# A change to a kernel

A Trainium2 kernel in Tile. Each change is traced through the code before it is run; then its result is given, and at the end why.

## The inputs

The reference program's inputs, by name, type and shape:

~~~text
L0_attn_x: float32 [4, 512, 128]
L0_attn_in_proj_w: float32 [512, 128]
L0_attn_in_proj_b: float32 [512]
L0_attn_conv_w: float32 [256, 1, 4]
L0_attn_conv_b: float32 [256]
L0_attn_dt_w: float32 [256, 256]
L0_attn_dt_b: float32 [256]
L0_attn_A_log: float32 [256, 16]
L0_attn_B_w: float32 [16, 256]
L0_attn_B_b: float32 [16]
L0_attn_C_w: float32 [16, 256]
L0_attn_C_b: float32 [16]
L0_attn_D: float32 [256]
L0_attn_out_w: float32 [128, 256]
L0_attn_out_b: float32 [128]
L0_ffn_gate_w: float32 [128, 8]
L0_ffn_gate_b: float32 [8]
L0_ffn_w1: float32 [8, 128, 512]
L0_ffn_b1: float32 [8, 512]
L0_ffn_w2: float32 [8, 512, 128]
L0_ffn_b2: float32 [8, 128]
L1_attn_w_qkv: float32 [128, 384]
L1_attn_w_proj: float32 [128, 128]
L1_attn_b_proj: float32 [128]
L1_attn_ln_gamma: float32 [128]
L1_attn_ln_beta: float32 [128]
L1_ffn_gate_w: float32 [8, 128]
L1_ffn_w1: float32 [8, 128, 704]
L1_ffn_w2: float32 [8, 704, 128]
L1_ffn_w3: float32 [8, 128, 704]
L2_attn_w_in: float32 [384, 128]
L2_attn_w_out: float32 [128, 128]
L2_attn_ln_gamma: float32 [128]
L2_attn_ln_beta: float32 [128]
L2_ffn_gate_w: float32 [128, 8]
L2_ffn_w1: float32 [8, 128, 64]
L2_ffn_b1: float32 [8, 64]
L2_ffn_w2: float32 [8, 64, 128]
L2_ffn_b2: float32 [8, 128]
L3_attn_qkv_w: float32 [384, 128]
L3_attn_qkv_b: float32 [384]
L3_attn_out_w: float32 [128, 128]
L3_attn_out_b: float32 [128]
L3_ffn_Wg: float32 [128, 16]
L3_ffn_W1: float32 [16, 128, 256]
L3_ffn_b1: float32 [16, 256]
L3_ffn_W2: float32 [16, 256, 128]
L3_ffn_b2: float32 [16, 128]
~~~

## The kernel

This version passes the check below. Parts that the changes do not touch are left out, as marked.

~~~python
import math
from contextlib import ExitStack, contextmanager
import concourse.bass as bass
import concourse.tile as tile
import ml_dtypes
import numpy as np
from concourse import mybir
from concourse._compat import with_exitstack
F32 = mybir.dt.float32
BF16 = mybir.dt.bfloat16
I32 = mybir.dt.int32
AF = mybir.ActivationFunctionType
ALU = mybir.AluOpType
AX = mybir.AxisListType
PSUM = bass.MemoryType.PSUM
DRAM = bass.MemoryType.DRAM
P = 128
B, L, D = 4, 512, 128
N = B * L
NC = N // P
EPS = 1e-5
NEG = -1e10
H, HD = 16, 8
NG = H // 4
QSCALE = 1.0 / math.sqrt(HD)
SUM = HD
PARTS, FAR, SHIFT = 6, 6 * HD, 60
# ... lines 28 to 33 stand in the diff
SLOTS = E3 * CAP3
NSC = SLOTS // P
_COLS = {}
_at = 0
for _name, _n in (
    ("in_b", 4), ("conv_w", 2 * KCONV), ("conv_b", 2), ("dt_b", 2), ("A_log", 2 * STATE), ("D", 2),
    ("B_b", 1), ("C_b", 1), ("b1_0", E0 * 4), ("b1_2", E2 // 2), ("b1_3", E3 * 2), ("b2_3", E3), ("q_b", 1), ("k_b", 1),
):
    _COLS[_name] = (_at, _n)
    _at += _n
NCOLS = _at
_ROWS = {n: i for i, n in enumerate(("out_b0", "b_proj1", "gamma1", "beta1", "gamma2", "beta2", "v_b3", "out_b3", "gate_b0"))}
_CST = {}
_at = 0
for _name, _n in (
    ("ident", P), ("rot", P), ("tri", P), ("tri8", 64), ("tri4", 16),
    ("iota", E3), ("ysel", P),
):
# ... lines 52 to 57 stand in the diff
    def put(name, v):
        at, n = _CST[name]
        c[:, at : at + n] = v
    i = np.arange(P)
    put("ident", np.eye(P))
    rot = np.zeros((P, P))
    for d in range(0, P, 2):
        rot[d + 1, d] = -1.0
        rot[d, d + 1] = 1.0
    put("rot", rot)
    put("tri", i[None, :] < i[:, None])
    for name, e in (("tri8", 8), ("tri4", 4)):
        k = np.arange(e)
# ... lines 71 to 76 stand in the diff
    kb = np.zeros((P, L), f)
    qb = np.zeros((P, NG, 2, L), f)
    pos = np.arange(L)
    for j in range(2):
        kb[64 * j + SHIFT : 64 * j + SHIFT + 3] = 1.0
        for b in range(L // P):
            r = 64 * j + FAR + 3 * b
            inside = pos // P == b
            kb[r] = inside
# ... lines 86 to 88 left out
            for g in range(NG):
                for m in range(2):
                    slope = 0.5 ** (4 * g + 2 * m + j)
                    qb[r, g, m] = sign * slope * (pos // P - b) * P
                    qb[r + 1, g, m] = sign * slope * (pos % P)
                    qb[r + 2, g, m] = -sign * slope
    dist = -np.abs(i[:, None] - i[None, :])
    diag = dist[:, None, :] * (0.5 ** np.arange(H))[None, :, None]
    mask = np.where(i[None, :] <= i[:, None], 0.0, NEG)
    b = np.concatenate([np.eye(P)[:, None], mask[:, None], diag], axis=1).astype(ml_dtypes.bfloat16)
    sel2 = np.zeros((PARTS, E2, E2, FF2), f)
# ... lines 100 to 106 stand in the diff
    out = {"x": a["L0_attn_x"].reshape(N, D)}
    def t(x):
        return np.ascontiguousarray(x)
    def chunked(x, n):
        return t(x.reshape(n, P, -1).transpose(1, 0, 2))
    cols = np.zeros((P, NCOLS), f)
    def put(name, v):
        at, n = _COLS[name]
        cols[: v.shape[0], at : at + n] = v.reshape(v.shape[0], n)
# ... lines 116 to 133 left out
    rows = np.zeros((len(_ROWS), D), f)
# ... lines 135 to 145 left out
    bc = np.concatenate([np.repeat(a["L0_attn_B_w"], 8, axis=0), np.repeat(a["L0_attn_C_w"], 8, axis=0)])
    out["m_bc"] = chunked(bc.T, 2)
    out["m_out"] = chunked(a["L0_attn_out_w"].T, 2)
    def attn(i, q, k, v, o):
        out[f"a{i}_qk"] = t(np.stack([q.reshape(D, D).T, k.reshape(D, D).T], axis=1))
        out[f"a{i}_vo"] = t(np.stack([v, o], axis=1))
    w = a["L1_attn_w_qkv"].T.reshape(3, H, HD, D)
    attn(1, w[0], w[1], w[2].reshape(D, D).T, a["L1_attn_w_proj"])
    w = a["L2_attn_w_in"].reshape(3, H, HD, D)
    attn(2, w[0], w[1], w[2].reshape(D, D).T, a["L2_attn_w_out"].T)
# ... lines 156 to 162 stand in the diff
def kernel_body(ctx: ExitStack, tc: tile.TileContext, ap: dict):
    nc = tc.nc
    act, dve, pool, pe = nc.scalar, nc.vector, nc.gpsimd, nc.tensor
    cpool = ctx.enter_context(tc.tile_pool(name="const", bufs=1))
    keep = ctx.enter_context(tc.tile_pool(name="keep", bufs=1))
    small = ctx.enter_context(tc.tile_pool(name="small", bufs=2))
    dram = ctx.enter_context(tc.tile_pool(name="dram", bufs=1, space=DRAM))
# ... lines 170 to 172 left out
    def bank(tag="bank"):
        tag = tag if psum["split"] else "bank"
        return psum["one"].tile([P, 512], F32, tag=tag, name=tag, bufs=psum["bufs"].get(tag, 2))
    @contextmanager
    def banks(name, wides, split=False, **bufs):
        with ExitStack() as st:
            if wides:
                psum["wide"] = st.enter_context(tc.tile_pool(name=f"{name}w", bufs=wides, space=PSUM))
            psum["one"] = st.enter_context(tc.tile_pool(name=f"{name}o", bufs=2, space=PSUM))
# ... lines 182 to 191 left out
    rows = cpool.tile([P, len(_ROWS), D], F32, name="rows")
# ... lines 193 to 198 left out
    eps = cpool.tile([P, 1], F32, name="eps")
    dve.memset(eps, EPS)
    def const(name):
        at, n = _CST[name]
        return cst[:, at : at + n]
    def col(name, i=0):
        at, _ = _COLS[name]
        return cols[:, at + i : at + i + 1]
    def row(name, n=4):
        r = _ROWS[name]
        return rows[:, r : r + 1, :].to_broadcast([P, n, D])
    ident = const("ident")
    sel2 = cpool.tile([PARTS * E2, E2 // 2, P], BF16, name="sel2")
    nc.sync.dma_start(out=sel2, in_=ap["c_sel2"])
    pick2 = cpool.tile([PARTS * E2, 3], F32, name="pick2")
    nc.sync.dma_start(out=pick2, in_=ap["c_pick2"])
    def norm_stats(src):
        st = small.tile([P, NC, 6], F32, tag="ln_st", name="ln_st")
        mv = small.tile([P, NC, 2], F32, tag="ln_mv", name="ln_mv")
        for c in range(NC):
            dve.bn_stats(out=st[:, c, :], in_=src[:, c, :])
            dve.bn_aggr(out=mv[:, c, :], in_=st[:, c, :])
        ve = small.tile([P, NC], F32, tag="ln_ve", name="ln_ve")
        dve.tensor_scalar(ve, mv[:, :, 1], EPS, None, ALU.add)
# ... lines 223 to 231 left out
        return mv, r
    def normalize(dst, src, stats=None, chunks=range(NC)):
        mv, r = stats or norm_stats(src)
        for c in chunks:
            dve.tensor_scalar(dst[:, c, :], src[:, c, :], mv[:, c, 0:1], r[:, c : c + 1], ALU.subtract, ALU.mult)
    def transpose_chunks(dst, src, n, first=0):
        for q in range(first // 4, n // 4):
            pt = bank("py" if q % 2 and n == NC else "bank")
# ... lines 240 to 245 stand in the diff
        transpose_chunks(xnT, s, NC)
        return xnT
    def end_layer(i, s, y):
        act.activation(y, y, AF.Silu)
        half = NC // 2
        out = ap["out"].rearrange("(c p) d -> p c d", p=P) if i == 3 else None
        for h in range(2):
            cs = slice(h * half, (h + 1) * half)
            dve.tensor_tensor(s[:, cs, :], s[:, cs, :], y[:, cs, :], ALU.mult)
            dve.tensor_tensor(x[:, cs, :], x[:, cs, :], s[:, cs, :], ALU.add)
            if i == 3:
                nc.sync.dma_start(out=out[:, cs, :], in_=x[:, cs, :])
    def gate_logits(at, e, xnT):
        pg = bank()
# ... lines 260 to 273 stand in the diff
    def over_sum(dst, v, e, of=None):
        sm = small.tile([P, NC], F32, tag="g_sm", name="g_sm")
        dve.tensor_reduce(sm, v if of is None else of, AX.X, ALU.add)
        dve.reciprocal(sm, sm)
        dve.tensor_tensor(dst, v, bc(sm, e), ALU.mult)
    def top2(v, e, scratch):
        sh = [P, NC, e, e]
        other = v[:, :, None, :].to_broadcast(sh)
        own = v[:, :, :, None].to_broadcast(sh)
        gt, eq = scratch(sh), scratch(sh)
        dve.tensor_tensor(gt, other, own, ALU.is_gt)
        dve.tensor_tensor(eq, other, own, ALU.is_equal)
        tri = const(f"tri{e}").rearrange("p (a b) -> p a b", b=e)[:, None, :, :].to_broadcast(sh)
        dve.tensor_tensor(eq, eq, tri, ALU.mult)
        dve.tensor_tensor(gt, gt, eq, ALU.add)
        sel = small.tile([P, NC, e], F32, tag="t2_sel", name="t2_sel")
        dve.tensor_reduce(sel, gt, AX.X, ALU.add)
        dve.tensor_scalar(sel, sel, 2.0, None, ALU.is_lt)
        return sel
    def weighted_bias(acc, cw, b2, e):
        for q in range(NC // 4):
# ... lines 295 to 301 stand in the diff
                pe.matmul(pa[:, i * P : (i + 1) * P], cwT[:, i * P : (i + 1) * P], b2, start=True, stop=True)
            act.copy(acc[:, 4 * q : 4 * q + 4, :], pa.rearrange("p (c d) -> p c d", d=D))
    def add_weighted(acc, py, cw, tb, e, first=False):
        for i in range(4):
            c = 4 * tb + i
            src = py[:, i * P : (i + 1) * P]
            if first:
                dve.tensor_scalar(acc[:, c, :], src, cw[:, c, e : e + 1], None, ALU.mult)
            else:
                dve.scalar_tensor_tensor(acc[:, c, :], src, cw[:, c, e : e + 1], acc[:, c, :], ALU.mult, ALU.add)
    def moe0_gate(xnT, scratch):
        lg, pv = gate_logits(0, E0, xnT)
# ... lines 314 to 316 left out
        sel = top2(lg, E0, scratch)
        ex = exp_shifted(lg, E0)
        dve.tensor_tensor(ex, ex, sel, ALU.mult)
        cw = small.tile([P, NC, E0], F32, tag="cw", name="cw")
        over_sum(cw, ex, E0)
        yield cw
    class Experts:
        def __init__(self, fp, xnT, cw, acc):
            self.fp, self.xnT, self.cw, self.acc = fp, xnT, cw, acc
            self.steps = [(e, tb) for e in range(E0) for tb in range(4)]
            self.w, self.h = {}, {}
        def load(self, e):
            if e < E0 and e not in self.w:
                w1 = self.fp.tile([P, FF0], F32, tag="w1", name="w1")
                nc.sync.dma_start(out=w1, in_=ap["f0_w1"][e])
                w2 = self.fp.tile([P, 4, D], F32, tag="w2", name="w2")
                nc.sync.dma_start(out=w2, in_=ap["f0_w2"][e].rearrange("(f p) d -> p f d", p=P))
                self.w[e] = (w1, w2)
# ... lines 335 to 345 left out
        def output(self, k):
            e, tb = self.steps[k]
            h, w2 = self.h.pop(k), self.w[e][1]
            py = bank("py")
            for i in range(4):
                cs = slice(i * P, (i + 1) * P)
                for f in range(4):
                    pe.matmul(py[:, cs], h[:, f, cs], w2[:, f, :], start=(f == 0), stop=(f == 3))
            return lambda: add_weighted(self.acc, py, self.cw, tb, e)
    def layer0(ctx0, mp, fp, s_out, acc):
# ... lines 356 to 370 left out
        xnT = keep.tile([P, N], F32, name="xnT")
        at, n = _COLS["A_log"]
# ... lines 373 to 415 left out
            w1 = mp.tile([P, L], F32, tag="w1", name="w1")
# ... lines 417 to 440 left out
        st = [{} for _ in tiles]
        last = len(tiles)
# ... lines 443 to 459 left out
                dve.tensor_tensor(dBx, batch[tiles[n][0]]["B"], st[n][1], ALU.mult)
# ... lines 461 to 480 left out
        def back(b):
            po = bank()
            for i in range(4):
                cs = slice(i * P, (i + 1) * P)
                for o in range(2):
                    pe.matmul(po[:, cs], batch[b][f"yz{o}"][:, cs], w_out[:, o, :], start=(o == 0), stop=(o == 1))
            return lambda: dve.tensor_tensor(
                s_out[:, 4 * b : 4 * b + 4, :], po.rearrange("p (c d) -> p c d", d=D), row("out_b0"), ALU.add
            )
# ... lines 490 to 504 left out
        engines = {mybir.EngineType.PE, mybir.EngineType.Activation, mybir.EngineType.DVE, mybir.EngineType.Pool}
        with tc.manual_schedule(engines=engines | {mybir.EngineType.SP}):
# ... lines 507 to 527 left out
            for n in range(LEAD + AHEAD):
                fetch(n, 0, AHEAD)
                if n == LEAD - 1:
                    cw = next(gate)
# ... lines 532 to 535 left out
            ex = Experts(fp, xnT, cw, acc)
            ex.load(0)
            drive(0)
            for n in range(last):
# ... lines 540 to 553 left out
                if n % 8 == 1:
                    experts(n // 4)
                    if r == 9 and b + 1 < B:
                        after(0, silus, b + 1)
                    after(0, exp_ln)
                if r == 10 and b:
                    after(0, lambda b: after(3, back(b)), b - 1)
                fetch(n + LEAD + AHEAD, 0, AHEAD)
                fetch(n + AHEAD, 1, AHEAD + 1)
                decay(n + LEAD + 1)
                drive(n + 1)
                scan(n)
                if n % 4 == 3 and n > 3:
                    sum_states(n // 4 - 1)
                while later.get(n):
                    fn, args = later[n].pop(0)
                    fn(*args)
            sum_states(last // 4 - 1)
            while any(later.values()):
                now += 1
                while later.get(now):
# ... lines 575 to 581 stand in the diff
        nc.sync.dma_start(out=wvo, in_=ap[f"a{i}_vo"])
        causal = i == 1
        kinds = ("q", "k")
        if i == 2:
            kinds = ("q", "k", "qr", "kr")
            rope = lp.tile([P, 2, L], F32, name="rope")
            nc.sync.dma_start(out=rope, in_=ap["c_rope"])
# ... lines 589 to 596 left out
        last = len(groups)
        st = [{} for _ in groups]
        outs = {}
        def pair(lhs, rhs, n, m, blk, lo, hi, rows, own):
            ps = wide()
            cs = slice(blk * P, (blk + 1) * P)
# ... lines 603 to 610 left out
        def values(b):
            vt = vaug[b % 2]
            pv = bank()
            for c in range(4):
                cs = slice(b * L + c * P, b * L + (c + 1) * P)
# ... lines 616 to 623 left out
        def split(t, d, b):
# ... lines 625 to 627 left out
            tt(t, t, d[:, :, 0, :], ALU.subtract)
            yield
            cp(d[:, :, 1, :], t)
            tt(d[:, 0, 2, :], t[:, 0, :], d[:, 0, 1, :], ALU.subtract)
            tt(d[:, 1, 3, :], t[:, 1, :], d[:, 1, 1, :], ALU.subtract)
            cp(d[:, 0, 3:5, :], d[:, 0, 0:1, :].to_broadcast([P, 2, L]))
            cp(d[:, 1, 2:6:3, :], d[:, 1, 0:1, :].to_broadcast([P, 2, L]))
            yield
            cp(d[:, 0, 5, :], d[:, 0, 1, :])
# ... lines 637 to 642 stand in the diff
                pe.matmul(w[:, m, :], wqk[:, m, :], xnT[:, ts], start=True, stop=True)
            t = lp.tile([P, 2, L], F32, tag="qk", name="qk")
            if i == 3:
                act.activation(t[:, 0, :], w[:, 0, :], AF.Identity, bias=qbs, scale=QSCALE)
                act.activation(t[:, 1, :], w[:, 1, :], AF.Identity, bias=col("k_b"))
            else:
                act.activation(t[:, 0, :], w[:, 0, :], AF.Identity, scale=QSCALE)
                act.copy(t[:, 1, :], w[:, 1, :])
# ... lines 651 to 654 left out
            if i == 2:
# ... lines 656 to 664 left out
                parts.append((r, lp.tile([P, 2, PARTS, L], BF16, tag="rparts", name="rparts")))
# ... lines 666 to 708 left out
            rows = lp.tile([12, L], BF16, tag="rows", name="rows", bufs=2)
# ... lines 710 to 720 left out
                s[kc] = lp.tile([P, 4, L], F32, tag="at", name="at", bufs=3)
# ... lines 722 to 743 left out
        def finish(n):
# ... lines 745 to 749 left out
            pt = bank()
# ... lines 751 to 765 left out
            o = outs.pop(b)
            oT = lp.tile([P, L], F32, tag="oT", name="oT")
            transpose_chunks(oT, o, 4)
            yield 1
            pp = bank()
            for c in range(4):
                pe.matmul(pp[:, c * P : (c + 1) * P], oT[:, c * P : (c + 1) * P], wvo[:, 1, :], start=True, stop=True)
            ppv = pp.rearrange("p (c d) -> p c d", d=D)
            sb = s_io[:, 4 * b : 4 * b + 4, :]
# ... lines 775 to 780 stand in the diff
            engines |= {mybir.EngineType.Pool, mybir.EngineType.SP}
        ahead, lead = {1: (8, 12), 2: (0, 8), 3: (7, 11)}[i]
        jobs = []
        free, went = [None], [False]
        def aside():
            free[0] = next(beside, None)
        def slot(k, second=False):
            bank_left = True
            for job in sorted(jobs, key=lambda j: j[0]):
                if job[0] <= k and bank_left:
                    got = next(job[1], None)
                    if got is None:
                        jobs.remove(job)
# ... lines 794 to 799 stand in the diff
                i == 2 or not second or not was
            ):
                aside()
                went[0] = True
        def begins(k):
            n, r = divmod(k + lead, 4)
            if r == 0 and n < last and (n % NG or n == 0):
                spread(n)
            if r == 2 and n < last and n % NG == 0 and n:
# ... lines 809 to 811 left out
        def step(k):
            begins(k)
            f = k + ahead
            for m in range(2):
                if f < 4 * last:
                    first_pass(f // 4, f % 4, m)
                if m == 1 and k > 0:
                    apply((k - 1) // 4, (k - 1) % 4)
                    if k % 4 == 0:
                        jobs.append([k + 1, finish(k // 4 - 1)])
                if k >= 0:
                    probabilities(k // 4, k % 4, m)
                if m == 0:
                    slot(k)
            if i != 2 and f % 4 == 3 and f < 4 * last:
                stages = shift(f // 4)
                next(stages)
# ... lines 829 to 834 stand in the diff
            for k in range(-lead, -ahead):
                begins(k)
            for k in range(-ahead, 4 * last):
                step(k)
            apply(last - 1, 3)
            jobs.append([k, finish(last - 1)])
            while jobs:
                k += 1
                slot(k)
            for _ in beside:
                pass
    def post_norm(i, s):
        normalize(s, s)
        for q in range(4):
# ... lines 849 to 892 stand in the diff
        w2 = fp.tile([P, E2 // 2, D], F32, name="w2")
        nc.sync.dma_start(out=w2, in_=ap["f2_w2"].rearrange("(g e) h d -> (e h) g d", e=2))
        b2 = fp.tile([PARTS * E2, D], BF16, name="b2")
        left = fp.tile([PARTS * E2, D], F32, name="left")
        for k in range(PARTS):
            nc.sync.dma_start(out=left[k * E2 : (k + 1) * E2, :], in_=ap["f2_b2"])
        yield
        part = fp.tile([PARTS * E2, D], BF16, name="part")
        dve.memset(b2, 0.0)
        for k in range(3):
            dve.tensor_copy(part, left)
# ... lines 904 to 909 stand in the diff
        ex = exp_shifted(lg, E2)
        yield
        over_sum(ex, ex, E2)
        yield
        both = fp.tile([P, 2, NC, E2, E2], F32, tag="h", name="t2")
        halves = [both[:, k] for k in range(2)]
        sel = top2(ex, E2, lambda sh: halves.pop())
        yield
        dve.tensor_tensor(ex, ex, sel, ALU.mult)
        tw = small.tile([P, NC], F32, tag="tw", name="tw")
        dve.tensor_reduce(tw, ex, AX.X, ALU.add)
        cw = small.tile([P, NC, E2], F32, tag="cw", name="cw")
# ... lines 922 to 930 left out
        for tb in range(4):
            ts = slice(tb * L, (tb + 1) * L)
            pt = psum["one"].tile([P, 2 * L], BF16, tag="bank", name="bank", bufs=psum["bufs"]["bank"])
            rows = PARTS * E2
            for i in range(4):
                pe.transpose(
                    pt[:rows, i * P : (i + 1) * P], cw6[:, 4 * tb + i].rearrange("p s e -> p (s e)"), ident_bf
                )
            cwT = fp.tile([rows, L], BF16, tag="cwT", name="cwT")
            dve.tensor_copy(cwT, pt[:rows, :L])
            yield
            h = fp.tile([P, E2 // 2, L], F32, tag="h", name="h")
            phs = [wide() for _ in range(2)]
            for g in range(E2 // 2):
                wg = w1[:, 2 * g : 2 * g + 2, :].rearrange("p e h -> p (e h)")
# ... lines 946 to 952 stand in the diff
                pe.matmul(pw, sel2[:, g, :], cwT, start=True, stop=True)
                dve.tensor_tensor(h[:, g, :], h[:, g, :], pw, ALU.mult)
                if g % 2:
                    yield
            for i in range(4):
                cs = slice(i * P, (i + 1) * P)
                py = bank()
                pe.matmul(py[:, :D], cwT[:, cs], b2, start=True, stop=False)
                for g in range(E2 // 2):
                    pe.matmul(py[:, :D], h[:, g, cs], w2[:, g, :], start=False, stop=g == E2 // 2 - 1)
                dve.tensor_copy(acc[:, 4 * tb + i, :], py[:, :D])
                yield
    def moe3(rp, xn, xnT, y):
        xbuf = dram.tile([SLOTS, D], F32, name="xbuf")
        obuf = dram.tile([SLOTS, D], F32, name="obuf")
        zero = rp.tile([P, D], F32, name="zero")
        pool.memset(zero, 0.0)
        nc.sync.dma_start(
            out=xbuf.rearrange("(c p) d -> p c d", p=P), in_=zero[:, None, :].to_broadcast([P, NSC, D])
        )
        lg, pv = gate_logits(E0 + E1 + E2, E3, xnT)
        act.copy(lg, pv)
        ex = exp_shifted(lg, E3)
        over_sum(ex, ex, E3)
        ve = rp.tile([P, 2, NC], F32, name="ve")
        dve.tensor_reduce(ve[:, 0, :], ex, AX.X, ALU.max)
        dve.tensor_tensor(ex, ex, bc(ve[:, 0, :], E3), ALU.is_equal)
        dve.tensor_tensor(ex, ex, const("iota")[:, None, :].to_broadcast([P, NC, E3]), ALU.mult)
        dve.tensor_reduce(ve[:, 1, :], ex, AX.X, ALU.min)
        dve.tensor_scalar(ve[:, 1, :], ve[:, 1, :], float(E3), None, ALU.add)
        pt = bank()
# ... lines 984 to 994 left out
        for _ in range(4):
            yield "free"
        yield
        rk = rp.tile([P, NC, 3], F32, name="rk")
# ... lines 999 to 1038 left out
        def load(e):
            if e < E3:
                w1 = rp.tile([P, FF3], F32, tag="w1", name="w1", bufs=2)
                nc.sync.dma_start(out=w1, in_=ap["f3_w1"][e])
                w2 = rp.tile([P, 2, D], F32, tag="w2", name="w2", bufs=3)
                nc.sync.dma_start(out=w2, in_=ap["f3_w2"][e].rearrange("(f p) d -> p f d", p=P))
                w[e] = (w1, w2)
        load(0)
        for _ in range(4):
# ... lines 1048 to 1075 left out
            xb = rp.tile([P, 2, CAP3], F32, tag="xb", name="xb", bufs=3)
# ... lines 1077 to 1089 left out
        def output(e):
            xb, _ = hid.pop(e)
            py = bank()
            for f in range(2):
                pe.matmul(py[:, :CAP3], w[e][1][:, f, :], xb[:, f, :], start=(f == 0), stop=(f == 1))
            dve.tensor_scalar(oT[:, e * CAP3 : (e + 1) * CAP3], py[:, :CAP3], 0.5, col("b2_3", e), ALU.mult, ALU.add)
# ... lines 1096 to 1112 left out
        for c in range(NC):
            pool.indirect_dma_start(
                out=y[:, c, :], out_offset=None, in_=obuf[:, :], in_offset=at_slot(c),
                bounds_check=SLOTS - 1, oob_is_err=False,
            )
    s = keep.tile([P, NC, D], F32, name="s")
    acc = keep.tile([P, NC, D], F32, name="acc")
    with banks("l0", 0, True, bank=3, py=1, dBx=2, B=1, y=1):
        with tc.tile_pool(name="moe0", bufs=2) as fp, tc.tile_pool(name="mamba", bufs=1) as mp:
# ... lines 1122 to 1124 left out
    with banks("l1", 3, True, bank=1, py=1), tc.tile_pool(name="heads", bufs=1) as hp:
        vaug = [hp.tile([P, 4, H, 32], F32, name=f"vaug{n}") for n in range(2)]
        def blocks(p, kind):
            return [[p.tile([P, L], BF16, name=f"{kind}{g}{m}") for m in range(2)] for g in range(NG)]
        pads = {k: blocks(hp, k) for k in ("q", "k")}
        for t in (*vaug, *(t for g in pads["q"] for t in g)):
            pool.memset(t, 0.0)
        for g in pads["k"]:
            for t in g:
                nc.sync.dma_start(out=t, in_=ap["c_kb"])
        def sum_column(v):
            for t in vaug:
# ... lines 1137 to 1153 stand in the diff
        xnT = begin_layer(s)
        with tc.tile_pool(name="attn3", bufs=1) as lp, tc.tile_pool(name="moe3", bufs=1) as rp:
            attention(3, lp, xnT, pads, vaug, s, moe3(rp, s, xnT, acc))
        end_layer(3, s, acc)
def kernel(**inputs):
    import concourse.bacc as bacc
    from concourse.bass_utils import run_bass_kernel_spmd
    arrays = _layout({k: np.asarray(v) for k, v in inputs.items()}) | _constants()
# ... lines 1162 to 1172 left out
~~~

## The check

Each version is built for the chip and then run in the instruction-level simulator with its race detector on. The run must end, and the outputs must be finite and agree with the reference within bounds. A version can fail by a data race, a semaphore race, a deadlock, NaN or inf, wrong values, a read of memory that it has not written, or a refusal by the build. The simulator fills memory that was never written with NaN and refuses most reads of bytes that still belong to an earlier tile. Tile gives a tile its slot at its first write; tiles of one tag take their slots in the order in which the code first writes them, while other ready work may be reordered; a deadlock over slots is found when the kernel is built.

## Change 1, to the kernel above

~~~diff
--- before.py
+++ after.py
@@ -28,6 +28,9 @@
 INNER, STATE, KCONV = 256, 16, 4
 E0, FF0 = 8, 512
 E1, FF1 = 4, 704
+NF1 = (FF1 + P - 1) // P
+SLOT1 = 256
+TILES1 = (2 * N - E1) // SLOT1 + E1
 E2, FF2 = 8, 64
 E3, FF3 = 16, 256
 CAP3 = math.ceil(1.25 * N / E3)
@@ -52,6 +55,12 @@
     _CST[_name] = (_at, _n)
     _at += _n
 NCST = _at
+_RT = {}
+_at = 0
+for _name, _n in (("before", P), ("ones", P), ("tile", TILES1), ("full", N // SLOT1), ("carry", E1 * NC)):
+    _RT[_name] = (_at, _n)
+    _at += _n
+NRT = _at
 def _constants():
     f = np.float32
     c = np.zeros((P, NCST), f)
@@ -71,6 +80,13 @@
         put(name, (k[None, :] < k[:, None]).reshape(1, -1))
     put("iota", np.arange(E3)[None, :] - E3)
     put("ysel", (np.arange(32)[None, None, :] == 8 * np.arange(4)[None, :, None] + i[:, None, None] % 8).reshape(P, P))
+    route = np.zeros((P, NRT), f)
+    for name, v in (
+        ("before", i[:, None] < i[None, :]), ("ones", 1.0), ("tile", np.arange(TILES1)),
+        ("full", SLOT1 * np.arange(N // SLOT1)), ("carry", np.tile(np.arange(NC) > 0, E1)),
+    ):
+        at, n = _RT[name]
+        route[:, at : at + n] = v
     th = np.repeat(f(1000.0) ** (f(-2.0) * np.arange(1, HD // 2 + 1, dtype=f) / f(HD)), 2).astype(f)
     args = np.arange(1, L + 1, dtype=f)[:, None] * th[None, :]
     rope = np.stack([np.tile(fn(args.astype(np.float64)).T, (H, 1)) for fn in (np.cos, np.sin)], axis=1).astype(f)
@@ -100,7 +116,7 @@
     sel2[:3] = np.eye(E2)[None, :, :, None]
     pick2 = np.repeat(np.eye(3, dtype=f)[[0, 1, 0, 2, 1, 0]], E2, axis=0)
     bf = ml_dtypes.bfloat16
-    return {"c_main": c, "c_rope": rope, "c_kb": kb.astype(bf), "c_qb": qb.astype(bf), "c_own": b, "c_pick2": pick2,
+    return {"c_main": c, "c_rope": rope, "c_kb": kb.astype(bf), "c_qb": qb.astype(bf), "c_own": b, "c_pick2": pick2, "c_route": route,
             "c_sel2": sel2.reshape(PARTS * E2, E2 // 2, P).astype(bf)}
 def _layout(a):
     f = np.float32
@@ -156,7 +172,11 @@
     attn(3, qkv3[:, 0], qkv3[:, 1], qkv3[:, 2].reshape(D, D).T, a["L3_attn_out_w"].T)
     for i, w1, w2 in ((0, "w1", "w2"), (1, "w1", "w2"), (2, "w1", "w2"), (3, "W1", "W2")):
         out[f"f{i}_w1"], out[f"f{i}_w2"] = a[f"L{i}_ffn_{w1}"], a[f"L{i}_ffn_{w2}"]
-    out["f1_w3"] = a["L1_ffn_w3"]
+    pad = NF1 * P - FF1
+    w1, w3 = (np.pad(out.pop("f1_w1") if n == "w1" else a["L1_ffn_w3"], ((0, 0), (0, 0), (0, pad))) for n in ("w1", "w3"))
+    w2 = np.pad(out.pop("f1_w2"), ((0, 0), (0, pad), (0, 0))).reshape(-1, NF1, P, D).transpose(0, 2, 1, 3)
+    w13 = np.stack([w.reshape(-1, D, NF1, P) for w in (w1, w3)], axis=3)
+    out["f1_w"] = t(np.concatenate([w13.reshape(-1, D, 2 * NF1 * P), w2.reshape(-1, P, NF1 * D)], axis=2).reshape(-1, 3 * NF1 * P))
     out["f0_b2"], out["f2_b2"] = a["L0_ffn_b2"], a["L2_ffn_b2"]
     return out
 @with_exitstack
@@ -240,6 +260,47 @@
             for i in range(4):
                 pe.transpose(pt[:, i * P : (i + 1) * P], src[:, 4 * q + i, :], ident)
             (act.copy if q % 2 else dve.tensor_copy)(dst[:, q * 512 : (q + 1) * 512], pt)
+    table = [None]
+    def use_exp():
+        if table[0] != "exp":
+            act.preload_act_table_set("natural_log_exp_and_others")
+            table[0] = "exp"
+    class Work:
+        def __init__(self):
+            self.queue = []
+        def add(self, key, stages):
+            self.queue.append((key, stages))
+        def step(self):
+            while self.queue:
+                got = next(self.queue[0][1], None)
+                if got is not None:
+                    return got
+                self.queue.pop(0)
+        def need(self, key):
+            while any(k == key for k, _ in self.queue):
+                self.step()
+    work = Work()
+    def rows_norm(dst, src):
+        st = small.tile([P, 4, 6], F32, tag="r_st", name="r_st")
+        mv = small.tile([P, 4, 2], F32, tag="r_mv", name="r_mv")
+        for c in range(4):
+            dve.bn_stats(out=st[:, c, :], in_=src[:, c, :])
+            dve.bn_aggr(out=mv[:, c, :], in_=st[:, c, :])
+        ve = small.tile([P, 4], F32, tag="r_ve", name="r_ve")
+        dve.tensor_scalar(ve, mv[:, :, 1], EPS, None, ALU.add)
+        r = small.tile([P, 4], F32, tag="r_r", name="r_r")
+        use_exp()
+        act.activation(r, ve, AF.Ln)
+        act.activation(r, r, AF.Exp, scale=-0.5)
+        yield 0
+        t = small.tile([P, 4], F32, tag="r_t", name="r_t")
+        dve.tensor_tensor(t, r, r, ALU.mult)
+        dve.tensor_tensor(t, t, ve, ALU.mult)
+        dve.tensor_scalar(t, t, -0.5, 1.5, ALU.mult, ALU.add)
+        dve.tensor_tensor(r, r, t, ALU.mult)
+        for c in range(4):
+            dve.tensor_scalar(dst[:, c, :], src[:, c, :], mv[:, c, 0:1], r[:, c : c + 1], ALU.subtract, ALU.mult)
+        yield 0
     def begin_layer(s):
         normalize(s, x)
         xnT = keep.tile([P, N], F32, name="xnT")
@@ -260,14 +321,14 @@
         pv = pg[:, : NC * e].rearrange("p (c e) -> p c e", e=e)
         for c in range(NC):
             pe.matmul(pv[:, c, :], xnT[:, c * P : (c + 1) * P], gates[:, at : at + e], start=True, stop=True)
-        lg = small.tile([P, NC, e], F32, tag=f"lg{e}", name=f"lg{e}")
+        lg = small.tile([P, NC, e], F32, tag=f"lg{e}", name=f"lg{e}", bufs=1)
         return lg, pv
     def bc(v, e):
         return v[:, :, None].to_broadcast([P, NC, e])
     def exp_shifted(lg, e):
         mx = small.tile([P, NC], F32, tag="g_mx", name="g_mx")
         dve.tensor_reduce(mx, lg, AX.X, ALU.max)
-        ex = small.tile([P, NC, e], F32, tag=f"g_ex{e}", name=f"g_ex{e}")
+        ex = small.tile([P, NC, e], F32, tag=f"g_ex{e}", name=f"g_ex{e}", bufs=1)
         dve.tensor_tensor(ex, lg, bc(mx, e), ALU.subtract)
         act.activation(ex, ex, AF.Exp)
         return ex
@@ -295,7 +356,7 @@
             pt = bank()
             for i in range(4):
                 pe.transpose(pt[:e, i * P : (i + 1) * P], cw[:, 4 * q + i, :], ident)
-            cwT = small.tile([e, 512], F32, tag="cwT", name="cwT")
+            cwT = small.tile([e, 512], F32, tag="cwT", name="cwT", bufs=1)
             act.copy(cwT, pt[:e, :])
             pa = bank()
             for i in range(4):
@@ -575,7 +636,7 @@
                     fn, args = later[now].pop(0)
                     fn(*args)
             back(B - 1)()
-    def attention(i, lp, xnT, pads, vaug, s_io, beside=iter(())):
+    def attention(i, lp, xnT, pads, vaug, s_io, beside=iter(()), done=lambda b: None):
         wqk = lp.tile([P, 2, P], F32, name="wqk")
         nc.sync.dma_start(out=wqk, in_=ap[f"a{i}_qk"])
         wvo = lp.tile([P, 2, D], F32, name="wvo")
@@ -637,6 +698,7 @@
             cp(d[:, 1, 4, :], d[:, 1, 1, :])
             yield
         def project(b):
+            work.need((i - 1, b))
             ts = slice(b * L, (b + 1) * L)
             w = wide()
             for m in range(2):
@@ -775,6 +837,7 @@
             dve.tensor_tensor(sb, ppv, row("out_b3") if i == 3 else sb, ALU.add)
             if i == 1:
                 pool.tensor_tensor(sb, sb, row("b_proj1"), ALU.add)
+            done(b)
             yield 1
         engines = {mybir.EngineType.PE, mybir.EngineType.Activation, mybir.EngineType.DVE}
         if i == 3:
@@ -794,6 +857,8 @@
                     else:
                         job[0] = k + 1
                         bank_left = not got
+            if bank_left and work.step() is not None:
+                return
             was = went[0]
             went[0] = False
             if free[0] == "free" or free[0] == "dve" and not second or free[0] is None and bank_left and (
@@ -829,6 +894,8 @@
                 jobs.append([k + 2, stages])
             slot(k, True)
         with tc.manual_schedule(engines=engines):
+            table[0] = None
+            use_exp()
             for _ in project(0):
                 pass
             aside()
@@ -849,44 +916,212 @@
             cs = slice(4 * q, 4 * q + 4)
             dve.tensor_tensor(s[:, cs, :], s[:, cs, :], row(f"gamma{i}"), ALU.mult)
             pool.tensor_tensor(s[:, cs, :], s[:, cs, :], row(f"beta{i}"), ALU.add)
-    def moe1(fp, xnT, acc):
-        nf = (FF1 + P - 1) // P
-        lg, pv = gate_logits(E0, E1, xnT)
-        act.copy(lg, pv)
-        ex = exp_shifted(lg, E1)
-        over_sum(ex, ex, E1)
-        sel = top2(ex, E1, lambda sh: fp.tile(sh, F32, tag="t2", name="t2"))
-        dve.tensor_tensor(ex, ex, sel, ALU.mult)
-        cw = small.tile([P, NC, E1], F32, tag="cw", name="cw")
-        over_sum(cw, ex, E1)
-        whole = FF1 // P
-        for e in range(E1):
-            w1 = fp.tile([P, FF1], F32, tag="w1", name="w1")
-            nc.sync.dma_start(out=w1, in_=ap["f1_w1"][e])
-            w3 = fp.tile([P, FF1], F32, tag="w3", name="w3")
-            nc.sync.dma_start(out=w3, in_=ap["f1_w3"][e])
-            w2 = fp.tile([P, nf, D], F32, tag="w2", name="w2")
+    def post_rows(i, s, b):
+        sb = s[:, 4 * b : 4 * b + 4, :]
+        yield from rows_norm(sb, sb)
+        dve.tensor_tensor(sb, sb, row(f"gamma{i}"), ALU.mult)
+        pool.tensor_tensor(sb, sb, row(f"beta{i}"), ALU.add)
+        yield 0
+    class Routed:
+        def __init__(self, rp, wp, s, xnT, rows):
+            self.rp, self.wp, self.s, self.xnT, self.rows = rp, wp, s, xnT, rows
+            self.xs = dram.tile([TILES1 * SLOT1, D], F32, name="xs1")
+            self.ys = dram.tile([TILES1 * SLOT1, D], F32, name="ys1")
+            self.w, self.x, self.h = {}, {}, {}
+        def at(self, a, c):
+            return bass.IndirectOffsetOnAxis(ap=self.pos[:, a, c : c + 1], axis=0)
+        def route(self):
+            rp, wp = self.rp, self.wp
+            tab = wp.tile([P, NRT], F32, name="route")
+            nc.sync.dma_start(out=tab, in_=ap["c_route"])
+            def table_of(name):
+                at, n = _RT[name]
+                return tab[:, at : at + n]
+            lg, pv = gate_logits(E0, E1, self.xnT)
+            act.copy(lg, pv)
+            for q in range(4):
+                cs = slice(4 * q, 4 * q + 4)
+                pool.tensor_copy(self.rows[:, cs, :], self.s[:, cs, :])
+            yield "dve"
+            ex = exp_shifted(lg, E1)
+            yield "dve"
+            over_sum(ex, ex, E1)
+            yield "dve"
+            sel = top2(ex, E1, lambda sh: wp.tile(sh, F32, tag="t2", name="t2", bufs=2))
+            yield "dve"
+            dve.tensor_tensor(ex, ex, sel, ALU.mult)
+            cw = small.tile([P, NC, E1], F32, tag="cw", name="cw")
+            over_sum(cw, ex, E1)
+            yield "dve"
+            sv = wp.tile([P, E1 * NC], F32, name="sv")
+            dve.tensor_copy(sv.rearrange("p (e c) -> p e c", e=E1), sel.rearrange("p c e -> p e c"))
+            upto = wp.tile([P, E1 * NC], F32, name="upto")
+            dve.tensor_tensor_scan(upto, table_of("carry"), sv, 0.0, ALU.mult, ALU.add)
+            prev = wp.tile([P, E1 * NC], F32, name="prev")
+            dve.tensor_tensor(prev, upto, sv, ALU.subtract)
+            yield
+            pr = bank()
+            n = E1 * NC
+            pe.matmul(pr[:, :n], table_of("before"), sv, start=True, stop=False)
+            pe.matmul(pr[:, :n], table_of("ones"), prev, start=False, stop=True)
+            last = upto.rearrange("p (e c) -> p e c", e=E1)[:, :, NC - 1]
+            pe.matmul(pr[:, n : n + E1], table_of("ones"), last, start=True, stop=True)
+            rk = wp.tile([P, n + E1], F32, name="rk")
+            dve.tensor_copy(rk, pr[:, : n + E1])
+            yield "dve"
+            nt = N // SLOT1
+            more = wp.tile([P, E1, nt], F32, name="more")
+            dve.tensor_tensor(
+                more, rk[:, n:, None].to_broadcast([P, E1, nt]),
+                table_of("full")[:, None, :].to_broadcast([P, E1, nt]), ALU.is_gt,
+            )
+            tl = wp.tile([P, E1], F32, name="tl")
+            dve.tensor_reduce(tl, more, AX.X, ALU.add)
+            end = wp.tile([P, E1], F32, name="end")
+            dve.tensor_tensor_scan(end, table_of("ones")[:, :E1], tl, 0.0, ALU.mult, ALU.add)
+            base = wp.tile([P, E1], F32, name="base")
+            dve.tensor_tensor(base, end, tl, ALU.subtract)
+            dve.tensor_scalar(base, base, float(SLOT1), 1.0, ALU.mult, ALU.add)
+            yield "dve"
+            pl = wp.tile([P, NC, E1], F32, name="pl")
+            dve.tensor_tensor(
+                pl, rk[:, :n].rearrange("p (e c) -> p c e", e=E1), base[:, None, :].to_broadcast([P, NC, E1]), ALU.add
+            )
+            dve.tensor_tensor(pl, pl, sel, ALU.mult)
+            two = wp.tile([P, 2, NC], F32, name="two")
+            dve.tensor_reduce(two[:, 1, :], pl, AX.X, ALU.max)
+            dve.tensor_reduce(two[:, 0, :], pl, AX.X, ALU.add)
+            dve.tensor_tensor(two[:, 0, :], two[:, 0, :], two[:, 1, :], ALU.subtract)
+            dve.tensor_tensor(pl, pl, bc(two[:, 1, :], E1), ALU.is_equal)
+            dve.tensor_scalar(two, two, -1.0, None, ALU.add)
+            self.pos = rp.tile([P, 2, NC], I32, name="pos")
+            dve.tensor_copy(self.pos, two)
+            yield "dve"
+            self.cw2 = rp.tile([P, 2, NC], F32, name="cw2")
+            dve.tensor_tensor(pl, pl, cw, ALU.mult)
+            dve.tensor_reduce(self.cw2[:, 1, :], pl, AX.X, ALU.add)
+            dve.tensor_tensor(pl, cw, pl, ALU.subtract)
+            dve.tensor_reduce(self.cw2[:, 0, :], pl, AX.X, ALU.add)
+            over = wp.tile([P, TILES1, E1], F32, name="over")
+            dve.tensor_tensor(
+                over, table_of("tile")[:, :, None].to_broadcast([P, TILES1, E1]),
+                end[:, None, :].to_broadcast([P, TILES1, E1]), ALU.is_ge,
+            )
+            et = wp.tile([P, TILES1], F32, name="et")
+            dve.tensor_reduce(et, over, AX.X, ALU.add)
+            dve.tensor_scalar(et, et, float(E1 - 1), None, ALU.min)
+            self.expert = rp.tile([P, TILES1], I32, name="expert")
+            dve.tensor_copy(self.expert, et)
+            yield "free"
+            for c in range(NC):
+                for a in range(2):
+                    pool.indirect_dma_start(
+                        out=self.xs[:, :], out_offset=self.at(a, c), in_=self.rows[:, c, :], in_offset=None,
+                        bounds_check=TILES1 * SLOT1 - 1, oob_is_err=False,
+                    )
+                    yield "free"
+                    yield "free"
+            for k in range(2):
+                self.load(k)
+                yield "free"
+        def load(self, k):
+            if k < TILES1:
+                e = nc.values_load(
+                    self.expert[0:1, k : k + 1], engines=[mybir.EngineType.SP], min_val=0, max_val=E1 - 1,
+                    skip_runtime_bounds_check_because="a count of at most E1, then the smaller of it and E1 - 1",
+                )
+                self.w[k] = self.wp.tile([P, 3, NF1 * P], F32, tag="w", name="w", bufs=3)
+                nc.sync.dma_start(out=self.w[k].rearrange("p a f -> p (a f)"), in_=ap["f1_w"][bass.ds(e * P, P), :])
+                self.x[k] = self.wp.tile([P, 2, D], F32, tag="xr", name="xr", bufs=3)
+                nc.sync.dma_start(
+                    out=self.x[k], in_=self.xs[k * SLOT1 : (k + 1) * SLOT1, :].rearrange("(h p) d -> p h d", p=P)
+                )
+        def turned(self, k):
+            pt = bank()
+            for h in range(2):
+                pe.transpose(pt[:, h * P : (h + 1) * P], self.x[k][:, h, :], ident)
+            self.x[k] = self.fp.tile([P, SLOT1], F32, tag="xT", name="xT", bufs=2)
+            dve.tensor_copy(self.x[k], pt[:, :SLOT1])
+        def output(self, k):
+            h, w = self.h.pop(k), self.w.pop(k)[:, 2, :]
+            py = bank("py")
+            for i in range(2):
+                cs = slice(i * P, (i + 1) * P)
+                for f in range(NF1):
+                    pe.matmul(py[:, cs], h[:, f, cs], w[:, f * P : (f + 1) * P], start=(f == 0), stop=(f == NF1 - 1))
+            yt = self.fp.tile([P, 2 * D], F32, tag="yt", name="yt", bufs=2)
+            act.copy(yt, py[:, : 2 * D])
             nc.sync.dma_start(
-                out=w2[:, :whole, :], in_=ap["f1_w2"][e, : whole * P, :].rearrange("(f p) d -> p f d", p=P)
+                out=self.ys[k * SLOT1 : (k + 1) * SLOT1, :].rearrange("(h p) d -> p h d", p=P),
+                in_=yt.rearrange("p (h d) -> p h d", d=D),
             )
-            nc.sync.dma_start(out=w2[: FF1 - whole * P, whole, :], in_=ap["f1_w2"][e, whole * P :, :])
-            for tb in range(4):
-                ts = slice(tb * 512, (tb + 1) * 512)
-                h = fp.tile([P, nf, 512], F32, tag="h", name="h", bufs=2)
-                for f in range(nf):
-                    n = min(P, FF1 - f * P)
+        def run(self, fp):
+            self.fp = fp
+            w13 = lambda k: self.w[k][:, :2, :].rearrange("p a f -> p (a f)").rearrange("p (f m j) -> p f m j", m=2, j=P)
+            self.load(2)
+            self.turned(0)
+            for k in range(TILES1):
+                h = self.h[k] = fp.tile([P, NF1, SLOT1], F32, tag="h", name="h", bufs=2)
+                wk = w13(k)
+                for f in range(0, NF1, 2):
                     ph = wide()
-                    for m, w in enumerate((w1, w3)):
-                        pe.matmul(ph[:n, m, :], w[:, f * P : f * P + n], xnT[:, ts], start=True, stop=True)
-                    act.activation(h[:n, f, :], ph[:n, 0, :], AF.Silu)
-                    dve.tensor_tensor(h[:n, f, :], h[:n, f, :], ph[:n, 1, :], ALU.mult)
-                py = bank("py" if tb % 2 else "bank")
-                for i in range(4):
-                    cs = slice(i * P, (i + 1) * P)
-                    for f in range(nf):
-                        n = min(P, FF1 - f * P)
-                        pe.matmul(py[:, cs], h[:n, f, cs], w2[:n, f, :], start=(f == 0), stop=(f == nf - 1))
-                add_weighted(acc, py, cw, tb, e, first=(e == 0))
+                    for g in range(2):
+                        for m in range(2):
+                            pe.matmul(
+                                ph[:, g, m * SLOT1 : (m + 1) * SLOT1], wk[:, f + g, m, :], self.x[k], start=True, stop=True
+                            )
+                    act.activation(h[:, f : f + 2, :], ph[:, :, :SLOT1], AF.Silu)
+                    dve.tensor_tensor(h[:, f : f + 2, :], h[:, f : f + 2, :], ph[:, :, SLOT1:], ALU.mult)
+                    if f == 0 and k:
+                        self.output(k - 1)
+                        self.load(k + 2)
+                    if f == 2 and k + 1 < TILES1:
+                        self.turned(k + 1)
+                    work.step()
+                table[0] = "silu"
+            self.output(TILES1 - 1)
+        def back(self, b, y, xnT):
+            yg = self.rp.tile([P, 4, D], F32, tag="yg", name="yg", bufs=2)
+            y = y[:, 4 * b : 4 * b + 4, :]
+            for c in range(4):
+                for a, to in enumerate((y, yg)):
+                    pool.indirect_dma_start(
+                        out=to[:, c, :], out_offset=None, in_=self.ys[:, :], in_offset=self.at(a, 4 * b + c),
+                        bounds_check=TILES1 * SLOT1 - 1, oob_is_err=False,
+                    )
+            yield 0
+            yield 0
+            yield 0
+            for c in range(4):
+                w = [self.cw2[:, a, 4 * b + c : 4 * b + c + 1] for a in range(2)]
+                dve.tensor_scalar(y[:, c, :], y[:, c, :], w[0], None, ALU.mult)
+                dve.scalar_tensor_tensor(y[:, c, :], yg[:, c, :], w[1], y[:, c, :], ALU.mult, ALU.add)
+            yield 0
+            yield from turn(b, self.s, y, yg, xnT)
+    def turn(b, s, yb, e, xnT):
+        cs = slice(4 * b, 4 * b + 4)
+        sb, xb = s[:, cs, :], x[:, cs, :]
+        if table[0] == "silu":
+            act.activation(yb, yb, AF.Silu)
+            yield 0
+        else:
+            use_exp()
+            act.activation(e, yb, AF.Exp, scale=-1.0)
+            yield 0
+            dve.tensor_scalar(e, e, 1.0, 3e38, ALU.add, ALU.min)
+            dve.reciprocal(e, e)
+            yield 0
+            pool.tensor_tensor(yb, yb, e, ALU.mult)
+            yield 0
+        dve.tensor_tensor(sb, sb, yb, ALU.mult)
+        dve.tensor_tensor(xb, xb, sb, ALU.add)
+        yield 0
+        yield from rows_norm(sb, xb)
+        pt = bank()
+        for c in range(4):
+            pe.transpose(pt[:, c * P : (c + 1) * P], sb[:, c, :], ident)
+        act.copy(xnT[:, b * L : (b + 1) * L], pt)
+        yield 1
     def moe2(fp, xnT, acc):
         w1 = fp.tile([P, E2, FF2], F32, name="w1")
         nc.sync.dma_start(out=w1, in_=ap["f2_w1"].rearrange("e d h -> d e h"))
@@ -904,6 +1139,8 @@
             dve.scalar_tensor_tensor(b2, part, pick2[:, k : k + 1], b2, ALU.mult, ALU.add)
             dve.tensor_tensor(left, left, part, ALU.subtract)
         yield
+        for b in range(B):
+            work.need((1, b))
         lg, pv = gate_logits(E0 + E1, E2, xnT)
         act.copy(lg, pv)
         yield
@@ -946,7 +1183,8 @@
                 pe.matmul(phs[g // 2][:, g % 2, :], wg, xnT[:, ts], start=True, stop=True)
             for g in range(E2 // 2):
                 act.activation(h[:, g, :], phs[g // 2][:, g % 2, :], AF.Gelu, bias=col("b1_2", g))
-            act.preload_act_table_set("natural_log_exp_and_others")
+            table[0] = None
+            use_exp()
             yield
             for g in range(E2 // 2):
                 pw = bank()
@@ -1137,17 +1375,23 @@
                 pool.memset(t[:, :, :, SUM : SUM + 1], v)
         sum_column(1.0)
         xnT = begin_layer(s)
-        with tc.tile_pool(name="attn1", bufs=1) as lp:
-            attention(1, lp, xnT, pads, vaug, s)
-        post_norm(1, s)
-        with tc.tile_pool(name="moe1", bufs=2) as fp:
-            moe1(fp, xnT, acc)
-        end_layer(1, s, acc)
-        sum_column(0.0)
-        xnT = begin_layer(s)
-        with tc.tile_pool(name="attn2", bufs=1) as lp, tc.tile_pool(name="moe2", bufs=1) as fp:
-            pads.update({k: blocks(lp, k) for k in ("qr", "kr")})
-            attention(2, lp, xnT, pads, vaug, s, moe2(fp, xnT, acc))
+        with tc.tile_pool(name="route1", bufs=1) as rp:
+            with tc.tile_pool(name="moe1w", bufs=1) as wp:
+                routed = Routed(rp, wp, s, xnT, acc)
+                with tc.tile_pool(name="attn1", bufs=1) as lp:
+                    attention(1, lp, xnT, pads, vaug, s, routed.route(), lambda b: work.add((0, b), post_rows(1, s, b)))
+                with tc.tile_pool(name="moe1", bufs=1) as fp, tc.manual_schedule(
+                    engines={mybir.EngineType.PE, mybir.EngineType.Activation, mybir.EngineType.DVE, mybir.EngineType.SP}
+                ):
+                    routed.run(fp)
+                    xnT = keep.tile([P, N], F32, name="xnT")
+                    for b in range(B):
+                        work.add((1, b), routed.back(b, acc, xnT))
+                    work.need((1, 0))
+            sum_column(0.0)
+            with tc.tile_pool(name="attn2", bufs=1) as lp, tc.tile_pool(name="moe2", bufs=1) as fp:
+                pads.update({k: blocks(lp, k) for k in ("qr", "kr")})
+                attention(2, lp, xnT, pads, vaug, s, moe2(fp, xnT, acc))
         post_norm(2, s)
         end_layer(2, s, acc)
         sum_column(1.0)
~~~

### Trace

1. Hunks in order.
- Constants: `NF1` = 6, `SLOT1` = 256, `TILES1` = (4096-4)//256+4 = 19, and the `_RT` table.
- `c_route` is built. `f1_w` packs w1, w3 and w2 into rows of 2304 floats per (expert, partition).
- New names are `use_exp`, `Work` and `rows_norm`, with `r_*` tags in `small`.
- `lg{e}`, `g_ex{e}` and `cwT` go to bufs=1.
- `attention` gains `done`, `work.need`, `work.step` and the table state.
- `moe1` is replaced by `Routed`: DRAM tiles `xs1` and `ys1`, tags `w`, `xr`, `xT`, `h`, `yt`, `yg`, and PSUM tags `bank`, `py` and wide.
- `turn` writes the new `xnT`. `moe2` waits for it, and the layer 1 and 2 driver is rewritten.

2. Is 19 tiles enough? Four counts sum to 4096, and the sum of ceil(n/256) is greatest when each count exceeds a multiple of 256 by as little as possible; that gives 15+4 = 19. An expert holds at most 2048 rows, which needs 8 entries of `full` (0, 256, ..., 1792), and `N // SLOT1` = 8. The sizes agree.

3. Weight packing. `w13` has shape (8, 128, 6, 2, 128), flattened to 1536, and w2 contributes 768, so the width is 2304 = `3 * NF1 * P`. In `run`, `"p (f m j) -> p f m j"` with m=2 recovers 6 x 2 x 128, and `self.w.pop(k)[:, 2, :]` begins at 1536. The padded columns give Silu(0)*0 = 0. The layout is right.

4. Positions. `carry` is 0 at c=0 of each expert, so the first scan restarts there and `prev` is the exclusive count over chunks. `before[k, m]` is 1 for k < m, so `pr` is the rank. Two matmuls accumulate into columns 0..63; the third has start=True on columns 64..67 of the same bank. It clears that bank's bits but not its data (the Trainium skill's PSUM page), and the first group has already ended, so it is harmless. `base` adds 1, and `two` later subtracts 1. For two chosen experts, the maximum and the sum minus the maximum give both positions. All positions are distinct and below 4864.

5. Does attention overwrite `s` before the rows are copied? `pool.tensor_copy(self.rows[:, cs, :], self.s[:, cs, :])` is in the first stage, which the `aside()` after `project(0)` emits, while `finish` writes `s_io` later in program order. Tile records that order, so the rows are the normalized input.

6. Slots by hand. `w` and `xr` have three slots: load(0) and load(1) come in `route`, and load(2) at the start of `run`. At k=1, f=0, `self.output(k - 1)` emits the last readers of w[0], then load(3) takes that slot; the reader of xr[0], `turned(0)`, is earlier. At k=9, output(8) precedes load(11). At k=18, load(20) is refused by `k < TILES1`. `h` at k takes the slot of k-2, whose output came in pass k-1. `xT` at k+1 is first written at f=2 of pass k, after the matmuls of pass k-1. `yt` follows the same pattern. No cycle appears here.

7. PSUM in `run`. The wide tile has two banks, and each holds m=0 and m=1 in disjoint 256 columns, each a single matmul, so neither start=True can lose a partial sum. `turned` and `turn` take `bank` and evacuate it at once. The wide pool (3 x 2) plus one `bank` and one `py` makes 8 banks. Whether an unprinted attention job holds `bank` across a yield while `work.need` runs cannot be read from the printed lines.

8. Does the work queue order layer 1's tail? Keys (0, b) come from `done(b)` and are queued ahead of (1, b). `step` takes the head only, so `post_rows` updates `s` before `turn` multiplies it. `project(b)` of layer 2 calls `work.need((i - 1, b))`, that is (1, b), before it reads `xnT`, and `moe2` needs all four before its gates. No generator re-enters itself, since neither `turn` nor `post_rows` calls `need`.

9. Activation tables. `table[0]` stays "exp" while the first Silu passes run, so `use_exp` may skip a preload. The Trainium skill's ScalarE page says a back-end pass places a load before every activation that needs one, so this is a cost only. In the exp branch of `turn`, `exp(-y)` overflows only for y below about -88; the printed lines do not bound y, but such a value is unlikely after weighted experts.

10. Who writes each byte of `xs1` before `load` reads it? The only writer is the scatter in `route`: 16 chunks x 2 choices x 128 rows = 4096 rows, at distinct positions. The tile has 19*256 = 4864 rows, so 768 rows have no writer. A count of 1030 would take 5 tiles, or 1280 rows, leaving 250 of that expert unwritten; tiles past `end[3]` have none written at all. `self.xs = dram.tile(...)` has no fill after it. By contrast `moe3` keeps its DMA of `zero` into all of `xbuf` before its scatter.

11. Are those rows read? `for k in range(TILES1)` has no runtime bound, and `load(k)` copies all of `self.xs[k * SLOT1 : (k + 1) * SLOT1, :]`. With 19 tiles against 16 tiles' worth of rows, some read unwritten rows for every possible routing. No schedule avoids it. The bytes are NaN in the simulator, and the DMA reads them.

12. Where would they go? `pe.transpose(pt[:, h * P : (h + 1) * P], self.x[k][:, h, :], ident)` would be fed the NaN rows. If the transpose only moves data, the NaN stays in the padding columns of `xT`; if it sums products with the identity, 0*NaN spreads over that half, live rows included. Either way, if no read on the way were refused, `ph` would hold NaN, then Silu would write NaN into `h`, then `yt` and `ys1`. Under the first reading `back` gathers only live positions, so the output could stay finite while NaN has passed through PE, ACT and DVE. Nothing masks a padding row.

13. Remaining places. `ys1` is written in full by 19 outputs before `back` gathers. `expert` is capped at 3, so `bass.ds(e * P, P)` stays within 512 rows. Pool reads only SBUF in `pool.tensor_tensor(yb, yb, e, ALU.mult)`. The old `xnT` has its last readers emitted before `turn` first writes the new one. `cwT` with one buffer alternates copy and matmul in order. These close.

14. Weighing. The certain event is the read of at least 768 unwritten DRAM rows, arriving as NaN and propagating through the expert's arithmetic. The unseen bank lifetimes of step 7 are only a possibility. The NaN could be reported as an unwritten read, or tolerated if only final outputs are inspected and transposes merely move data. The likeliest outcome is a failure with NaN on the way, first met when the padded tiles enter `turned`.

Verdict before the run: it produces NaN or inf (chance of passing: 30 in 100).

### Result

The version produced NaN or inf.

~~~text
NonfiniteError: xs1_3602 has 32000 nan elements, 97.65625%
~~~

## Trying a fix

Steps 10 and 11 found this. One `load` reads 256 x 128 = 32768 elements of `xs1`; 32000 NaN is 97.65625% of them, so 250 rows lack a writer and 6 are routed. The DRAM tile needs a zero fill before the scatter, as `xbuf` has.

~~~diff
--- before.py
+++ after.py
@@ -935,4 +935,9 @@
             tab = wp.tile([P, NRT], F32, name="route")
             nc.sync.dma_start(out=tab, in_=ap["c_route"])
+            zero = wp.tile([P, 2, D], F32, tag="xr", name="xr", bufs=3)
+            pool.memset(zero, 0.0)
+            nc.sync.dma_start(
+                out=self.xs.rearrange("(c p) d -> p c d", p=P), in_=zero[:, :1, :].to_broadcast([P, 2 * TILES1, D])
+            )
             def table_of(name):
                 at, n = _RT[name]
~~~

The fill writes all 38 x 128 = 4864 rows, and Tile orders each scatter after it, so padding rows arrive as zeros and leave the expert as zeros. The zero tile borrows an `xr` slot, so no SBUF is added; `load(2)` reuses it long after the fill is issued. The remaining risk is a fault later in `run`, `back` or `turn` that this stop hid, such as a bank lifetime or the sigmoid built from Exp. Chance of passing: 80 in 100.

The patched version passed the check.

The patched version passed, which bears out the missing fill; it was not run on a chip. It cures the fault: padding rows hold zeros before any `load`, and the routing stays as the change set it. The scatters now wait for all 4864 rows to be filled, and `load(2)` takes the slot that `zero` used.

## Why change 1 failed

A fixed-size tile may be copied whole only if every row of it has a writer, whatever the routing. The rule stated under the check supplies the rest: memory that was never written holds NaN. Before the change `moe1` took its inputs from `xnT`, which is written in full, so no row lacked a writer.

On a chip the same loads would bring stale HBM bytes. `back` gathers live rows only, so finite stale values would do no damage. Stale NaN or inf could reach live rows if `pe.transpose` multiplies by `ident`; the Trainium skill's TensorE page calls a transpose a MATMUL with `transpose_mode` on.

The trace in hindsight. Steps 10 and 11 decided it. The example of 1030 rows in step 10 leaves the same remainder as the tile in the message.

Step 14 is false in "first met when the padded tiles enter `turned`". The message names `xs1`, so the load, before `turned`, likely met the NaN. For the same reason the propagation through the expert's arithmetic, which step 14 calls certain, was likely never reached.

The result leaves open the question of step 12 about the transpose. Step 7 rested on left-out lines; the patched version keeps that code and passes, so no bank fault showed there. The view of step 9 that an overflow of `exp(-y)` is unlikely was a guess.

To carry over. When a change scatters a data-dependent number of rows into a padded DRAM buffer and then reads whole fixed-size tiles, count the rows written against the rows read, and look for the fill that covers the difference.
